# A change to a kernel

A Trainium2 kernel in raw Bass. Each change is traced through the code before it is run; then its result is given, and at the end why.

## The inputs

From the reference program:

~~~python
kernel_name = 'mk_gps_d1_gnn_r8_8db45e'
~~~

The reference program's inputs, by name, type and shape:

~~~text
x: float32 [6250, 512]
src: int32 [100000]
dst: int32 [100000]
L0_gnn_W: float32 [512, 512]
L0_gnn_a_src: float32 [512]
L0_gnn_a_dst: float32 [512]
L0_gnn_bias: float32 [512]
L0_mix_Wqkv: float32 [1536, 512]
L0_mix_temperature: float32 [8, 1, 1]
L0_mix_Wproj: float32 [512, 512]
L0_mix_bproj: float32 [512]
L0_ffn_router_w: float32 [512, 8]
L0_ffn_w1: float32 [8, 512, 256]
L0_ffn_b1: float32 [8, 256]
L0_ffn_w2: float32 [8, 256, 512]
L0_ffn_b2: float32 [8, 512]
L0_ffn_gamma: float32 [8, 512]
L0_ffn_beta: float32 [8, 512]
~~~

## The kernel

This version passes the check below. Parts that the changes do not touch are left out, as marked.

~~~python
from contextlib import ExitStack
import numpy as np
import concourse.bass as bass
from concourse import mybir
F32 = mybir.dt.float32
BF16 = mybir.dt.bfloat16
I32 = mybir.dt.int32
U32 = mybir.dt.uint32
ALU = mybir.AluOpType
ACT = mybir.ActivationFunctionType
AX = mybir.AxisListType
ds = bass.ds
P = 128
N, D, E = 6250, 512, 100000
NT = -(-N // P)
NP = NT * P
# ... lines 17 to 22 left out
ET = EP // P
# ... lines 24 to 28 left out
NE, F = 8, 256
FC = F // P
ST = 2 * N // P + NE
# ... lines 32 to 36 left out
LT = 8
LC = ET // LT
assert LC % 2 == 0 and NT <= LC and LT * NT <= D
VISIT = 65536 // VT + 1
def const_layout():
    parts = {
        "ident": np.eye(P),
# ... lines 44 to 50 stand in the diff
        "ones": np.ones((P, 1)),
        "head_of_row": np.kron(np.eye(2 * KC), np.ones((HD, 1))).reshape(KC, P, 2 * KC).transpose(1, 0, 2).reshape(P, -1),
        "rows_of_head": np.pad(np.kron(np.eye(2 * KC), np.ones((1, HD))), ((0, P - 2 * KC), (0, 0))),
        "ones_row": np.ones((P, P)),
        "minus_half": np.full((P, 1), -0.5),
        "ln_eps": np.full((P, 1), LN_EPS),
        "ffn_eps": np.full((P, 1), FFN_EPS),
        "tile_base": np.arange(P)[:, None] * P,
        "edge_tile_id": np.tile(np.arange(ET), (P, 1)),
# ... lines 60 to 63 left out
    at, out = {}, 0
    for name, a in parts.items():
        at[name] = (out, out + a.shape[1])
        out += a.shape[1]
    return np.concatenate([parts[n] for n in parts], 1).astype(np.float32), at
def tiles(eng, n=NT, r=2):
# ... lines 70 to 74 left out
def tiles_behind(eng, n=NT):
# ... lines 76 to 79 left out
def lagged(eng, n, depth, last=1, r=2):
    at = lambda tau: tuple((tau - k, (tau - k) % r, (tau - k) // r) if 0 <= tau - k < n else None for k in range(depth + 1))
    lo = depth + (n - last - depth) % r
    for tau in range(lo):
        yield at(tau)
    with eng.Fori(0, (n - last - lo) // r) as i:
        for q in range(r):
            yield tuple((r * i + (lo + q - k), (lo + q - k) % r, i + (lo + q - k) // r) for k in range(depth + 1))
    for tau in range(n - last, n + depth):
        yield at(tau)
class Steps:
    def __init__(self, eng, sem, k):
        self.eng, self.sem, self.k, self.base, self.n = eng, sem, k, 0, 0
    def round(self, r):
        assert self.n in (0, self.k), (self.n, self.k)
        self.base, self.n = r * self.k, 0
    def done(self, ins):
        self.n += 1
        ins.then_inc(self.sem, 1)
    def settle(self):
        self.eng.wait_ge(self.sem, self.base + self.n)
def gps_layer(nc, a, out):
    _, at = const_layout()
    dram = lambda name, shape, dt=F32: nc.dram_tensor(name, shape, dt).ap()
# ... lines 104 to 109 left out
    xf_rows = dram("xf_rows", [NP + P, D + NE])
    b2_split = dram("b2_split", [3, NE * D], BF16)
    with ExitStack() as whole:
        def sem(name):
            return whole.enter_context(nc.semaphore(name))
        def sb(scope, name, shape, dt=F32):
            return scope.enter_context(nc.sbuf_tensor(name, shape, dt))
# ... lines 117 to 119 left out
        def hold(eng, s, value):
            name = str(eng.engine)
            if name not in held:
                held[name] = sem(f"held_{len(held)}")
            eng.wait_ge(s, value)
            eng.sem_inc(held[name], 1)
        cst = sb(whole, "cst", list(a["consts"].shape))
        C = {n: cst[:, lo:hi] for n, (lo, hi) in at.items()}
# ... lines 128 to 139 left out
        with ExitStack() as sc:
# ... lines 141 to 146 left out
            wproj_in = sem("wproj_in")
# ... lines 148 to 161 left out
            loaded = sem("setup_loaded")
            ints = sem("setup_ints")
            saved = sem("setup_saved")
            r_loaded = sem("range_loaded")
            tri = sem("range_offsets")
            with ps:
                u_ps = psum(ps, "u_ps")
                off_ps = psum(ps, "off_ps")
                u_done = sem("u_done")
# ... lines 171 to 200 left out
                        nc.tensor.matmul(off_ps[0:NT, 0:1], C["before"][0:NT, 0:NT], rout[:, 1:2],
                                         start=True, stop=True).then_inc(tri, 1)
# ... lines 203 to 261 left out
            with pj:
# ... lines 263 to 268 left out
                with ExitStack() as nm:
# ... lines 270 to 273 left out
                    x_in = [sem(f"x_in{s}") for s in range(XR)]
                    x_free, bn_ready, mv_ready, rstd_ready, xn_ready, T_done, xnT_ready, xnT_kept, e_done, e_kept, ln_kept = (psem("n_" + n) for n in (
                        "x_free", "bn_ready", "mv_ready", "rstd_ready", "xn_ready", "T_done", "xnT_ready", "xnT_kept", "e_done", "e_kept", "ln_kept"))
                    with nc.Block() as block:
# ... lines 278 to 284 left out
                        def _(pool):
                            for t, s, i in tiles(pool, NT, XR):
                                pool.wait_ge(mv_ready, t + 1)
                                pool.wait_ge(ln_kept, t + 1)
                                nc.gpsimd.tensor_tensor(sd[s][:, 0:1], mv[s][:, 1:2], C["ln_eps"], ALU.add).then_inc(rstd_ready, 1)
                                pool.wait_ge(rstd_ready, 2 * t + 1)
                                nc.gpsimd.tensor_tensor(sd[s][:, 1:2], sd[s][:, 0:1], C["minus_half"], ALU.pow).then_inc(rstd_ready, 1)
                        @block.vector
                        def _(dve):
                            dve.sem_inc(ln_kept, XR)
                            dve.sem_inc(T_done, XR)
                            for now, back in lagged(dve, NT, 1, 1, XR):
# ... lines 297 to 303 left out
                                if back:
# ... lines 305 to 308 left out
                                    nc.vector.tensor_scalar(xn[s][:], xb[s][:], mv[s][:, 0:1], sd[s][:, 1:2],
                                                            ALU.subtract, ALU.mult).then_inc(xn_ready, 1)
                                    nc.vector.tensor_scalar(ln_keep[:, ds(t, 1), 0], sd[s][:, 1:2], 1.0, None, ALU.add)
                                    nc.vector.scalar_tensor_tensor(ln_keep[:, ds(t, 1), 1], mv[s][:, 0:1], -1.0, sd[s][:, 1:2],
                                                                   ALU.mult, ALU.mult).then_inc(ln_kept, 1)
# ... lines 314 to 332 left out
                        def _(act):
                            act.sem_inc(xnT_ready, XR)
                            act.sem_inc(e_done, 2)
                            for now, back in lagged(act, NT, 1, 1, XR):
                                if now:
                                    t, s, i = now
                                    act.wait_ge(T_done, t + 1 + XR)
                                    act.wait_ge(xnT_kept, t - 1) if not isinstance(t, int) or t > 1 else None
# ... lines 341 to 352 left out
                hot = [sb(pj, f"hot{s}", [P, LT * P], BF16) for s in (0, 1)]
# ... lines 354 to 360 left out
                lo_in = [sem(f"lo_in{s}") for s in range(4)]
                h_out = [sem(f"h_out{s}") for s in (0, 1)]
                g_in = sem("g_in")
                low_step, fetched, h_done, hb_ready, split = (psem("k_" + n) for n in ("low_step", "fetched", "h_done", "hb_ready", "split"))
                apart, hot_ready, rows_done, rows_free, mask_ready, cols_ready = (psem("k_" + n) for n in (
                    "apart", "hot_ready", "rows_done", "rows_free", "mask_ready", "cols_ready"))
                hot_odd = psem("k_hot_odd")
                with nc.Block() as block:
# ... lines 369 to 440 left out
                    def _(dve):
# ... lines 442 to 444 left out
                        steps = Steps(dve, split, 0)
                        def step(ins):
                            steps.done(ins)
                            steps.settle()
# ... lines 449 to 460 left out
                            nc.vector.tensor_tensor(mask[b][:], cols, C["iota_row"][:, 0:NT].unsqueeze(1).broadcast_to([P, LT, NT]),
                                                    ALU.is_equal).then_inc(mask_ready, 1)
# ... lines 463 to 490 left out
            def load_ranges(eng, t, n):
                _, found = nc.values_load_multi_w_load_instructions(ranges[:, ds(4 * t, 4 * n - 1)], [eng.engine], min_val=-ET, max_val=NT * ET,
# ... lines 493 to 495 left out
            def visit_ranges(eng):
                second = []
                def of(t):
                    if second:
                        return second.pop()
                    both = load_ranges(eng, t, 1 if isinstance(t, int) else 2)
# ... lines 502 to 506 left out
            with ExitStack() as pk:
# ... lines 508 to 531 left out
                pb_in, rest_step, rest_ready = (sem("r_" + n) for n in ("pb_in", "rest_step", "rest_ready"))
                with nc.Block() as block:
# ... lines 534 to 572 left out
                    def _(dve):
# ... lines 574 to 582 left out
                            nc.vector.tensor_scalar(window[:], C["iota_row"], C["tile_start"][:, ds(t, 1)], None, ALU.add).then_inc(win_ready, 1)
# ... lines 584 to 607 left out
                        steps = Steps(dve, fin, 0)
                        steps.n = 1
                        def step(ins):
                            steps.done(ins)
                            steps.settle()
# ... lines 613 to 721 left out
        with ExitStack() as ag:
# ... lines 723 to 750 left out
            rs_step, mixed_ready, part_ready, o_ready, elu_step, x2_step, x2_ready = (sem("a_" + n) for n in (
                "rs_step", "mixed_ready", "part_ready", "o_ready", "elu_step", "x2_step", "x2_ready"))
            bn_ready, mv_ready, var_ready, rstd_ready, nm_ready, xf_ready, T_done, xfT_ready, l_done, l_copied = (sem("a_" + n) for n in (
# ... lines 754 to 756 left out
            with nc.Block() as block:
                @block.sync
                def _(sp):
# ... lines 760 to 766 left out
                    for now, back, _, _, back4, _, back6 in lagged(sp, NT, 6):
# ... lines 768 to 777 left out
                        if back6:
                            t, s, i = back6
                            sp.wait_ge(xf_ready, t + 3)
                            sp.dma_start(xf_rows[ds(t * P, P), 0:D], xf[s][:]).then_inc(xf_out[s], 16)
# ... lines 782 to 797 left out
                def _(pool):
                    range_of = visit_ranges(pool)
                    for now, _, _, back3 in lagged(pool, NT, 3):
                        if now:
                            t, s, i = now
                            first, limit, shift = range_of(t)
                            with pool.Fori(first, limit, VT) as at_tile:
                                v = visit_no(pool, at_tile, shift)
                                for p in range(VT // 2):
                                    pool.wait_ge(idx_ready, VT // 2 * v + p + 1)
                                    hold(pool, row_used, VT * v + 2 * p + 2)
                                    for j in (2 * p, 2 * p + 1):
                                        nc.gpsimd.indirect_dma_start(G[j][:], None, h_rows, bass.IndirectOffsetOnAxis(ap=idx[:, j:j + 1], axis=0)).then_inc(row_in[j], 16)
                        if back3:
# ... lines 812 to 814 left out
                            nc.gpsimd.tensor_tensor(sd[s][:, 0:1], mv[s][:, 1:2], C["ln_eps"], ALU.add).then_inc(var_ready, 1)
                            pool.wait_ge(var_ready, t + 1)
                            nc.gpsimd.tensor_tensor(sd[s][:, 1:2], sd[s][:, 0:1], C["minus_half"], ALU.pow).then_inc(rstd_ready, 1)
                @block.scalar
                def _(act):
                    range_of = visit_ranges(act)
                    act.sem_inc(landed, VT // 2)
                    def widened(t, s):
                        act.wait_ge(inv_ready, t + 2)
                        act.wait_ge(spread_done, t + 1)
                        nc.scalar.copy(wide[s][:].rearrange("p (h d) -> p h d", d=HD), den[:].unsqueeze(2).broadcast_to([P, NH, HD])).then_inc(wide_ready, 1)
                    widened(0, 0)
                    widened(1, 1)
                    for now, _, back2, _, back4, back5, back6 in lagged(act, NT, 6, 3):
# ... lines 829 to 850 left out
                        if back6:
                            t, s, i = back6
                            hold(act, l_done, t + 2)
                            nc.scalar.copy(logits[:, ds(t, 1), :], l_ps[:, 0:NE].unsqueeze(1)).then_inc(l_copied, 1)
# ... lines 855 to 859 left out
                        if back4:
# ... lines 861 to 864 left out
                            nc.scalar.activation(xf[s][:], x2[s][:], ACT.Identity, bias=nm[s][:], scale=sd[s][:, 1:2]).then_inc(xf_ready, 1)
                        if back2:
# ... lines 867 to 869 left out
                            nc.scalar.activation(o[:], mixed[s][:], ACT.Identity, scale=rs[s][:, 0:1]).then_inc(o_ready, 1)
                            act.wait_ge(o_ready, t + 3)
                            nc.scalar.activation(below[:], o[:], ACT.Relu, scale=-1.0).then_inc(elu_step, 1)
                            act.wait_ge(elu_step, 2 * t + 1)
                            nc.scalar.activation(eo[:], below[:], ACT.Exp, scale=-1.0).then_inc(elu_step, 1)
                @block.tensor
                def _(pe):
# ... lines 877 to 886 left out
                    def turn(t):
                        pe.wait_ge(cap_ready, t + 2)
                        hold(pe, inv_ready, t + 1)
                        nc.tensor.transpose(den_ps[:, P:P + NH], capped[:], C["ident"][0:NH, 0:NH]).then_inc(turned, 1)
# ... lines 891 to 896 left out
                    def total(t):
                        pe.wait_ge(total_ready, t + 1)
                        pe.wait_ge(rs_step, 2 * t + 1)
                        nc.tensor.matmul(s_ps[:, 0:1], w_total[:], C["ones"], start=True, stop=True).then_inc(s_done, 1)
                    def visit(v, s, opens):
                        for j in range(VT):
                            pe.wait_ge(w_ready, VT * v + j + 1)
                            pe.wait_ge(row_in[j], 16 * v + 16)
                            nc.tensor.matmul(acc_ps[s][:], W[:, j, :], G[j][:], start=(opens and j == 0), stop=(j == VT - 1),
                                             skip_group_check=True).then_inc(row_used, 1)
# ... lines 907 to 951 left out
                def _(dve):
# ... lines 953 to 972 left out
                    for one in (x2_out, xf_out):
                        for s in (0, 1):
                            dve.sem_inc(one[s], 16)
# ... lines 976 to 979 left out
                    def inverses(t):
                        dve.wait_ge(turned, t + 2)
                        dve.wait_ge(den_done, min(t + 2, NT) if isinstance(t, int) else t + 2)
                        hold(dve, wide_ready, t + 1)
                        nc.vector.reciprocal(den[:], den_ps[:, P:P + NH]).then_inc(inv_ready, 1)
                    def scaled_q(t, s):
                        hold(dve, spread_done, t + 3)
                        hold(dve, y_done, t + 1)
                        nc.vector.tensor_tensor(qd[s][:], qT[:, :, ds(t * P, P)], spread_ps[:].rearrange("p (c k) -> p c k", c=KC), ALU.mult).then_inc(qd_ready, 1)
                    def visit(v, at_tile, opens):
# ... lines 990 to 992 left out
                        for j in range(VT):
# ... lines 994 to 997 left out
                            nc.vector.scalar_tensor_tensor(W[:, j, :], window[:], dst_col[:, ds(at_tile + j, 1)], e_top[:, half, j % HT, :],
                                                           ALU.is_equal, ALU.min).then_inc(w_ready, 1)
# ... lines 1000 to 1010 left out
                    for now, back, back2, back3 in lagged(dve, NT, 3, 3):
                        if now:
                            t, s, i = now
                            first, limit, shift = range_of(t)
                            nc.vector.tensor_scalar(window[:], C["iota_row"], C["tile_start"][:, ds(t, 1)], None, ALU.add).then_inc(window_ready, 1)
# ... lines 1016 to 1053 left out
                        if back:
                            t, s, i = back
                            dve.wait_ge(rs_step, 2 * t + 3)
                            nc.vector.scalar_tensor_tensor(mixed[s][:], own[s][:], w_self[:, ds(t, 1)], acc_ps[s][:], ALU.mult, ALU.add).then_inc(mixed_ready, 1)
# ... lines 1058 to 1070 left out
                        if back3:
# ... lines 1072 to 1074 left out
                            nc.vector.scalar_tensor_tensor(nm[s][:], mv[s][:, 0:1], -1.0, sd[s][:, 1:2], ALU.mult, ALU.mult).then_inc(nm_ready, 1)
        graph.close()
        with ExitStack() as ex:
            w1 = sb(ex, "w1", [P, NE, KC, F])
            w2 = sb(ex, "w2", [P, NE, FC, D])
            b1 = sb(ex, "b1", [P, NE, FC])
            b2_part = sb(ex, "b2_part", [3, NE, D], BF16)
            ones16 = sb(ex, "ones16", [P, P], BF16)
# ... lines 1083 to 1089 stand in the diff
                rest, spare = sb(ro, "rest", [P, NT, NE]), sb(ro, "spare", [P, NT, NE])
                pick = sb(ro, "pick", [P, 2, NT, NE])
                picked_by = sb(ro, "picked_by", [P, NT, NE])
                run = [sb(ro, f"run{s}", [P, NT, NE]) for s in (0, 1)]
                end = [sb(ro, f"end{s}", [P, NE]) for s in (0, 1)]
# ... lines 1095 to 1104 stand in the diff
                b2_nat, b2_left = sb(ro, "b2_nat", [P, NE * D // P]), sb(ro, "b2_left", [P, 2, NE * D // P])
                b2_piece = [sb(ro, f"b2_piece{k}", [P, NE * D // P], BF16) for k in range(3)]
                b2_in, b2_cut = sem("r_b2_in"), sem("r_b2_cut")
# ... lines 1108 to 1116 stand in the diff
                        sp.dma_start(b2_nat[:], a["b2"].rearrange("e (q c) -> (e q) c", c=NE * D // P)).then_inc(b2_in, 16)
                        sp.wait_ge(nobody_ready, 1)
                        sp.dma_start(xf_rows[NP:NP + P, :], nobody[:]).then_inc(kept, 16)
                        sp.dma_start(out[NP:NP + P, :], nobody[:, 0:D]).then_inc(kept, 16)
                        sp.wait_ge(weight_ready, 1)
                        sp.dma_start(xf_rows[0:NP, D:D + NE].rearrange("(t p) e -> p t e", p=P), weight[:]).then_inc(kept, 16)
                        for k in range(3):
                            sp.wait_ge(b2_cut, 2 * k + 1)
                            sp.dma_start(b2_split[k, :].rearrange("(p c) -> p c", p=P), b2_piece[k][:]).then_inc(kept, 16)
                        sp.wait_ge(kept, 96)
                        sp.dma_start(b2_part[:].rearrange("k e d -> k (e d)"), b2_split).then_inc(kept, 16)
# ... lines 1128 to 1166 stand in the diff
                            step(V.tensor_tensor(spare[:], left[:], every_expert(top[:, k, :]), ALU.is_equal))
                            step(V.scalar_tensor_tensor(spare[:], spare[:], -100.0, expert_id, ALU.mult, ALU.add))
                            step(V.tensor_reduce(first[:], spare[:], AX.X, ALU.min))
                            step(V.tensor_scalar(first[:], first[:], 100.0, None, ALU.add))
                            step(V.tensor_tensor(pick[:, k], expert_id, every_expert(first[:]), ALU.is_equal))
                            if k == 0:
                                step(V.scalar_tensor_tensor(rest[:], pick[:, 0], -3e38, logits[:], ALU.mult, ALU.add))
                        V.tensor_tensor(dif[:, 0, :], top[:, 1, :], top[:, 0, :], ALU.subtract).then_inc(dif_ready, 1)
                        for k in (0, 1):
                            step(V.tensor_tensor(pick[:, k], pick[:, k], every_expert(C["real"]), ALU.mult))
                        V.tensor_tensor(picked_by[:], pick[:, 0], pick[:, 1], ALU.add).then_inc(picks_ready, 1)
# ... lines 1178 to 1187 left out
                        dve.wait_ge(exp_ready, 1)
# ... lines 1189 to 1194 left out
                        dve.wait_ge(picks_counted, 1)
# ... lines 1196 to 1212 left out
                        ends = end[eside]
# ... lines 1214 to 1217 left out
                        for k in (0, 1):
                            step(V.tensor_tensor(spare[:], pick[:, k], other[:], ALU.mult))
                            step(V.tensor_reduce(slot_f[:, k, :], spare[:], AX.X, ALU.add))
                        step(V.tensor_tensor(slot_f[:], slot_f[:], C["past_end"].unsqueeze(1).broadcast_to([P, 2, NT]), ALU.add))
                        step(V.tensor_copy(listed_i[:], slot_f[:]))
                        step(V.tensor_scalar(part_i[:], listed_i[:], P.bit_length() - 1, None, ALU.arith_shift_right))
# ... lines 1224 to 1244 stand in the diff
                rows, gate = ring(R8, "xs", [P, D + NE]), ring(R8, "gate", [P, 2])
                IG = R8 // 2
                idx_get, idx_add = ring(2, "idx_get", [P, IG], I32), ring(2, "idx_add", [P, IG], I32)
                w1_now, rowsT, hidT = ring(2, "w1_now", [P, KC, F]), ring(2, "xsT", [P, KC, P]), ring(2, "hidT", [P, FC, P])
                z, zn, y = ring(2, "z", [P, D]), ring(2, "zn", [P, D]), ring(2, "y", [P, D])
                zbn, zmv, zsd, zrn = ring(2, "zbn", [P, 6]), ring(2, "zmv", [P, 2]), ring(2, "zsd", [P, 2]), ring(2, "zrn", [P, 2])
                T_ps, hid_ps, o_ps = ([psum(ep, f"{n}{s}") for s in (0, 1)] for n in ("xT_ps", "hid_ps", "o_ps"))
                rows_in = [sem(f"xs_in{s}") for s in range(R8)]
                get_in, add_in, y_out = ([sem(f"{n}{s}") for s in (0, 1)] for n in ("get_in", "add_in", "y_out"))
                (w1_ready, T_done, T_ready, hid_done, hid_ready, o_done, z0_ready, zbn_ready, zmv_ready,
# ... lines 1255 to 1271 stand in the diff
                    @block.sync
                    def _(sp):
                        for now, _, back2, *_ in lagged(sp, -(-ST // IG), 4):
                            if now:
                                g, s, i = now
                                if not isinstance(g, int) or g >= 2:
                                    for b in range(s * IG, s * IG + IG):
                                        hold(sp, rows_in[b], 16 * i)
                                sp.dma_start(idx_get[s][:], token_of[:, ds(g * IG, IG)]).then_inc(get_in[s], 16)
                            if back2:
                                g, s, i = back2
                                if not isinstance(g, int) or g >= 2:
                                    hold(sp, y_out[1], g * (8 * IG) - 8 * IG)
                                sp.dma_start(idx_add[s][:], token_of[:, ds(g * IG, IG)]).then_inc(add_in[s], 16)
                    @block.gpsimd
                    def _(pool):
                        pool.wait_ge(weights_in, 16 * 5)
                        for now, _, _, _, _, _, _, _, back8, _, back10 in lagged(pool, ST, 10, 1, R8):
                            if now:
                                t, b, i = now
                                if b % IG == 0:
                                    hold(pool, get_in[b // IG], 16 * i + 16)
                                hold(pool, z0_ready, t + 1)
                                nc.gpsimd.indirect_dma_start(rows[b][:], None, xf_rows, bass.IndirectOffsetOnAxis(ap=idx_get[b // IG][:, b % IG:b % IG + 1], axis=0)).then_inc(rows_in[b], 16)
                            if back10:
                                t, b, i = back10
                                s, i2 = halves(b, i)
                                if not isinstance(t, int) or t > 0:
                                    hold(pool, y_out[1 - s], 16 * i2 + 16 * s)
                                if b % IG == 0:
                                    hold(pool, add_in[b // IG], 16 * i + 16)
                                hold(pool, y_ready, t + 3)
                                nc.gpsimd.indirect_dma_start(out, bass.IndirectOffsetOnAxis(ap=idx_add[b // IG][:, b % IG:b % IG + 1], axis=0), y[s][:], None,
                                                             compute_op=ALU.add).then_inc(y_out[s], 16)
                            if back8:
                                t, b, i = back8
                                s = b % 2
                                pool.wait_ge(zmv_ready, t + 1)
                                pool.wait_ge(zrn_ready, t + 1)
                                nc.gpsimd.tensor_tensor(zsd[s][:, 0:1], zmv[s][:, 1:2], C["ffn_eps"], ALU.add).then_inc(zvar_ready, 1)
                                pool.wait_ge(zvar_ready, t + 1)
                                nc.gpsimd.tensor_tensor(zsd[s][:, 1:2], zsd[s][:, 0:1], C["minus_half"], ALU.pow).then_inc(zsd_ready, 1)
                        pool.wait_ge(y_out[0], 16 * (ST // 2 + 1))
                        pool.wait_ge(y_out[1], 16 * (ST // 2))
                    @block.tensor
                    def _(pe):
                        pe.wait_ge(weights_in, 16 * 5)
# ... lines 1319 to 1325 stand in the diff
                                pe.wait_ge(rows_in[b], 16 * i + 16)
                                pe.wait_ge(T_ready, t + 1)
                                for c in range(KC):
                                    last = nc.tensor.transpose(T_ps[s][:, c * P:(c + 1) * P], rows[b][:, c * P:(c + 1) * P], C["ident"])
                                last.then_inc(T_done, 1)
                            if back:
# ... lines 1332 to 1341 left out
                            if back2:
# ... lines 1343 to 1346 left out
                                pe.wait_ge(z0_ready, t - 1 + R8)
# ... lines 1348 to 1351 left out
                                last.then_inc(o_done, 1)
                    @block.scalar
                    def _(act):
                        act.wait_ge(weights_in, 16 * 5)
# ... lines 1356 to 1362 stand in the diff
                                act.wait_ge(T_done, t + 3)
                                act.wait_ge(hid_done, t + 1)
                                nc.scalar.copy(rowsT[s][:].rearrange("p c k -> p (c k)"), T_ps[s][:]).then_inc(T_ready, 1)
                            if back:
                                t, b, i = back
# ... lines 1368 to 1379 left out
                            if back3:
                                t, b, i = back3
                                s = b % 2
                                act.wait_ge(zrn_ready, t + 3)
                                act.wait_ge(y_ready, t + 1)
                                nc.scalar.activation(zn[s][:], z[s][:], ACT.Identity, bias=zrn[s][:, 1:2], scale=zrn[s][:, 0:1]).then_inc(zn_ready, 1)
                    @block.vector
                    def _(dve):
                        dve.wait_ge(weights_in, 16 * 5)
                        dve.sem_inc(z0_ready, R8)
# ... lines 1390 to 1396 stand in the diff
                                new = expert(2)
                                hold(dve, o_done, t + 3)
                                hold(dve, zn_ready, t + 1)
                                nc.vector.tensor_copy(gate[b][:, 0:1], rows[b][:, ds(new + D, 1)])
                                nc.vector.tensor_scalar(gate[b][:, 1:2], rows[b][:, ds(new + D, 1)], -1.0, None, ALU.mult)
                                nc.vector.tensor_tensor(z[s][:], o_ps[s][:], rows[b][:, 0:D], ALU.add).then_inc(z0_ready, 1)
                            if back3:
                                t, b, i = back3
                                s = b % 2
                                dve.wait_ge(zsd_ready, t + 1)
                                dve.wait_ge(zn_ready, t + 1)
                                nc.vector.tensor_tensor(zrn[s][:, 0:1], zsd[s][:, 1:2], gate[b][:, 0:1], ALU.mult)
                                nc.vector.scalar_tensor_tensor(zrn[s][:, 1:2], zmv[s][:, 0:1], zsd[s][:, 1:2], gate[b][:, 1:2],
                                                               ALU.mult, ALU.mult).then_inc(zrn_ready, 1)
                            if back4:
# ... lines 1412 to 1415 left out
                                nc.vector.tensor_tensor(zn[s][:], zn[s][:], of(gamma, old), ALU.mult).then_inc(zg_ready, 1)
                            if back4:
# ... lines 1418 to 1422 left out
                                nc.vector.scalar_tensor_tensor(y[s][:], of(beta, old), gate[b][:, 0:1], zn[s][:], ALU.mult, ALU.add).then_inc(y_ready, 1)
                            if back2:
# ... lines 1425 to 1429 left out
                                nc.vector.bn_aggr(zmv[s][:], zbn[s][:]).then_inc(zmv_ready, 1)
def lay_out(inputs):
    f = lambda n: np.asarray(inputs[n])
    pad = lambda v, n, c: np.concatenate([v, np.full((n - v.shape[0],) + v.shape[1:], c, v.dtype)])
    rows = lambda w: np.ascontiguousarray(w.reshape(-1, P, w.shape[-1]).transpose(1, 0, 2))
# ... lines 1435 to 1461 left out
~~~

## The check

Each version is built for the chip and then run in the instruction-level simulator with its race detector on. The run must end, and the outputs must be finite and agree with the reference within bounds. A version can fail by a data race, a semaphore race, a deadlock, NaN or inf, wrong values, a read of memory that it has not written, or a refusal by the build. The simulator fills memory that was never written with NaN and refuses most reads of bytes that still belong to an earlier tile.

## Change 1, to the kernel above

~~~diff
--- before.py
+++ after.py
@@ -44,7 +44,7 @@
         "iota_row": np.tile(np.arange(P), (P, 1)),
         "iota_col": np.arange(P)[:, None],
         "minus_col": -np.arange(P)[:, None],
-        "node_no": np.arange(NT)[None, :] * P + np.arange(P)[:, None] + 1,
+        "row_no": np.arange(P)[:, None] + 1,
         "nobody": NP + np.arange(P)[:, None] + 1,
         "tile_start": np.tile(np.arange(NT) * P, (P, 1)),
         "same_head": np.kron(np.eye(2), np.ones((64, 64))),
@@ -1083,7 +1083,9 @@
             gamma = sb(ex, "gamma", [P, NE, D])
             beta = sb(ex, "beta", [P, NE, D])
             token_of = sb(ex, "token_of", [P, P], I32)
-            expert_of = sb(ex, "expert_of", [1, ST], I32)
+            PK = 8
+            packs = -(-(ST + 4) // PK) + 1
+            expert_pack = sb(ex, "expert_pack", [1, packs], I32)
             weights_in = sem("expert_weights_in")
             with ExitStack() as ro:
                 top, first, dif = sb(ro, "top_logit", [P, 2, NT]), sb(ro, "first", [P, NT]), sb(ro, "dif", [P, 2, NT])
@@ -1095,10 +1097,13 @@
                 filled, filled_i = sb(ro, "filled", [P, NE]), sb(ro, "filled_i", [P, NE], I32)
                 start = sb(ro, "start_of", [P, NE])
                 slot_f, listed_i, part_i = sb(ro, "slot_f", [P, 2, NT]), sb(ro, "listed_i", [P, 2, NT], I32), sb(ro, "part_i", [P, 2, NT], I32)
-                hi, lo = sb(ro, "slot_hi", [P, 2, NT]), sb(ro, "slot_lo", [P, 2, NT])
-                at_or_past, owner = sb(ro, "at_or_past", [1, ST, NE]), sb(ro, "owner", [1, ST])
-                hot_hi, hot_lo = ([sb(ro, f"{n}{k}", [P, P]) for k in (0, 1)] for n in ("hot_hi", "hot_lo"))
-                zero16 = sb(ro, "zero16", [P, P], BF16)
+                hi, lo = sb(ro, "slot_hi", [P, 2, NT], BF16), sb(ro, "slot_lo", [P, 2, NT], BF16)
+                iota16 = sb(ro, "iota16", [P, P], BF16)
+                at_or_past, owner, packed = sb(ro, "at_or_past", [1, packs * PK, NE]), sb(ro, "owner", [1, packs, PK]), sb(ro, "packed", [1, packs])
+                QT = 7
+                assert NT % QT == 0 and NT < P
+                hot_lo, hot_hi = ([sb(ro, f"{n}{b}", [P, 2, QT, w], BF16) for b in (0, 1)] for n, w in (("hot_lo", P), ("hot_hi", ST)))
+                named = [sb(ro, f"named{b}", [P, 2, QT, 2, ST], BF16) for b in (0, 1)]
                 gates = sb(ro, "gates", [P, 2, NT])
                 weight = sb(ro, "weight", [P, NT, NE])
                 nobody = sb(ro, "nobody", [P, D + NE])
@@ -1108,9 +1113,9 @@
                 unlisted, token_f = sb(ro, "unlisted", [P, P]), sb(ro, "token_f", [P, P])
                 ahead_ps, count_ps, token_ps = psum(ro, "ahead_ps"), psum(ro, "count_ps"), psum(ro, "token_ps")
                 weight_ready, nobody_ready, kept = sem("r_weight_ready"), sem("r_nobody_ready"), sem("r_kept")
-                r_step, dif_ready, exp_ready, picks_ready, picks_counted, hot_ready, hot_used, zero_ready, tokens_done = (
-                    sem("r_" + n) for n in ("step", "dif_ready", "exp_ready", "picks_ready", "picks_counted", "hot_ready", "hot_used",
-                                            "zero_ready", "tokens_done"))
+                r_step, dif_ready, exp_ready, picks_ready, picks_counted, lo_ready, hi_ready, row_named, tile_named, hot_used = (
+                    sem("r_" + n) for n in ("step", "dif_ready", "exp_ready", "picks_ready", "picks_counted", "lo_ready", "hi_ready", "row_named",
+                                            "tile_named", "hot_used"))
                 with nc.Block() as block:
                     @block.sync
                     def _(sp):
@@ -1128,39 +1133,57 @@
                         sp.wait_ge(kept, 112)
                     @block.gpsimd
                     def _(pool):
-                        nc.gpsimd.memset(zero16[:], 0.0).then_inc(zero_ready, 1)
+                        nc.gpsimd.memset(nobody[:], 0.0).then_inc(nobody_ready, 1)
                         nc.gpsimd.memset(ones16[:], 1.0)
-                        nc.gpsimd.memset(nobody[:], 0.0).then_inc(nobody_ready, 1)
                         for dst, src in ((w1[:], a["w1"]), (w2[:], a["w2"]), (b1[:], a["b1"]),
                                          (gamma[:], a["gamma"].partition_broadcast(P)), (beta[:], a["beta"].partition_broadcast(P))):
                             nc.gpsimd.dma_start(dst, src).then_inc(weights_in, 16)
+                        for c in range(NT // QT):
+                            b = c % 2
+                            pool.wait_ge(hi_ready, c + 1)
+                            if c >= 2:
+                                pool.wait_ge(hot_used, c - 1)
+                            for k in (0, 1):
+                                last = nc.gpsimd.tensor_scalar(named[b][:, k, :, 0, :], hot_hi[b][:, k], C["row_no"], None, ALU.mult)
+                            last.then_inc(row_named, 1)
                     @block.scalar
                     def _(act):
                         act.wait_ge(dif_ready, 1)
                         nc.scalar.activation(dif[:, 1, :], dif[:, 0, :], ACT.Exp).then_inc(exp_ready, 1)
+                        for c in range(NT // QT):
+                            b = c % 2
+                            act.wait_ge(hi_ready, c + 1)
+                            if c >= 2:
+                                act.wait_ge(hot_used, c - 1)
+                            for j in range(QT):
+                                last = nc.scalar.activation(named[b][:, :, j, 1, :], hot_hi[b][:, :, j, :], ACT.Copy, scale=float(c * QT + j))
+                            last.then_inc(tile_named, 1)
                     @block.tensor
                     def _(pe):
                         flat = lambda v: v.rearrange("p t e -> p (t e)")
                         pe.wait_ge(picks_ready, 1)
                         nc.tensor.matmul(ahead_ps[:, 0:NT * NE], C["before"], flat(picked_by[:]), start=True, stop=True)
                         nc.tensor.matmul(count_ps[:, 0:NT * NE], C["ones_row"], flat(picked_by[:]), start=True, stop=True).then_inc(picks_counted, 1)
-                        pe.wait_ge(zero_ready, 1)
-                        nc.tensor.matmul(token_ps[:, 0:P], zero16[:], zero16[:], start=True, stop=False, skip_group_check=True)
-                        with pe.Fori(0, NT) as t:
+                        for c in range(NT // QT):
+                            b = c % 2
+                            pe.wait_ge(lo_ready, c + 1)
+                            pe.wait_ge(row_named, c + 1)
+                            pe.wait_ge(tile_named, c + 1)
                             for k in (0, 1):
-                                pe.wait_ge(hot_ready, 2 * t + k + 1)
-                                nc.tensor.matmul(token_ps[:, 0:P], hot_lo[k][:], hot_hi[k][:], start=False, stop=False, skip_group_check=True).then_inc(hot_used, 1)
-                        nc.tensor.matmul(token_ps[:, 0:P], zero16[:], zero16[:], start=False, stop=True, skip_group_check=True).then_inc(tokens_done, 1)
+                                for j in range(QT):
+                                    last = nc.tensor.matmul(token_ps[:, 0:2 * ST], hot_lo[b][:, k, j, :], named[b][:, k, j].rearrange("p o s -> p (o s)"),
+                                                            start=(c + k + j == 0), stop=(c == NT // QT - 1 and k == 1 and j == QT - 1))
+                            last.then_inc(hot_used, 1)
                     @block.vector
                     def _(dve):
                         steps = Steps(dve, r_step, 0)
-                        dve.sem_inc(hot_used, 2)
                         def step(ins):
                             steps.done(ins)
                             steps.settle()
                         every_expert = lambda v: v.unsqueeze(2).broadcast_to([P, NT, NE])
                         every_tile = lambda v: v.unsqueeze(1).broadcast_to([P, NT, NE])
                         V = nc.vector
+                        step(V.tensor_copy(iota16[:], C["iota_row"]))
                         expert_id = every_tile(C["iota_row"][:, 0:NE])
                         for k, left in ((0, logits), (1, rest)):
                             step(V.tensor_reduce(top[:, k, :], left[:], AX.X, ALU.max))
@@ -1224,21 +1247,32 @@
                         step(V.tensor_copy(hi[:], part_i[:]))
                         step(V.tensor_scalar(part_i[:], listed_i[:], P - 1, None, ALU.bitwise_and))
                         step(V.tensor_copy(lo[:], part_i[:]))
-                        step(V.tensor_tensor(at_or_past[:], C["iota_row"][0:1, 0:ST].unsqueeze(2).broadcast_to([1, ST, NE]),
-                                             ends[0:1, :].unsqueeze(1).broadcast_to([1, ST, NE]), ALU.is_ge))
-                        step(V.tensor_reduce(owner[:], at_or_past[:], AX.X, ALU.add))
-                        step(V.tensor_scalar(owner[:], owner[:], float(NE - 1), None, ALU.min))
-                        step(V.tensor_copy(expert_of[:], owner[:]))
-                        with dve.Fori(0, NT) as t:
-                            for k in (0, 1):
-                                dve.wait_ge(hot_used, 2 * t + k + 1)
-                                V.tensor_scalar(hot_hi[k][:], C["iota_row"], hi[:, k, ds(t, 1)], None, ALU.is_equal)
-                                V.tensor_scalar(hot_lo[k][:], C["iota_row"], lo[:, k, ds(t, 1)], C["node_no"][:, ds(t, 1)],
-                                                ALU.is_equal, ALU.mult).then_inc(hot_ready, 1)
-                        dve.wait_ge(tokens_done, 1)
-                        step(V.tensor_scalar(unlisted[:], token_ps[:, 0:P], 0.0, C["nobody"], ALU.is_equal, ALU.mult))
-                        step(V.scalar_tensor_tensor(token_f[:], token_ps[:, 0:P], -1.0, unlisted[:], ALU.add, ALU.add))
-                        step(V.tensor_copy(token_of[:], token_f[:]))
+                        for c in range(NT // QT):
+                            b = c % 2
+                            if c >= 2:
+                                dve.wait_ge(row_named, c - 1)
+                                dve.wait_ge(tile_named, c - 1)
+                                dve.wait_ge(hot_used, c - 1)
+                            for hot, of, w, ready in ((hot_hi, hi, ST, hi_ready), (hot_lo, lo, P, lo_ready)):
+                                for k in (0, 1):
+                                    last = V.tensor_tensor(hot[b][:, k], iota16[:, 0:w].unsqueeze(1).broadcast_to([P, QT, w]),
+                                                           of[:, k, c * QT:(c + 1) * QT].unsqueeze(2).broadcast_to([P, QT, w]), ALU.is_equal)
+                                last.then_inc(ready, 1)
+                        flat = owner[:].rearrange("o g k -> o (g k)")
+                        step(V.tensor_scalar(filled[:], ends[:], 4.0, None, ALU.add))
+                        step(V.tensor_tensor(at_or_past[:], C["iota_row"][0:1, 0:packs * PK].unsqueeze(2).broadcast_to([1, packs * PK, NE]),
+                                             filled[0:1, :].unsqueeze(1).broadcast_to([1, packs * PK, NE]), ALU.is_ge))
+                        step(V.tensor_reduce(flat, at_or_past[:], AX.X, ALU.add))
+                        step(V.tensor_scalar(flat, flat, float(NE - 1), None, ALU.min))
+                        step(V.tensor_copy(packed[:], owner[:, :, 0]))
+                        for k in range(1, PK):
+                            step(V.scalar_tensor_tensor(packed[:], owner[:, :, k], float(NE ** k), packed[:], ALU.mult, ALU.add))
+                        step(V.tensor_copy(expert_pack[:], packed[:]))
+                        dve.wait_ge(hot_used, NT // QT)
+                        step(V.tensor_scalar(unlisted[:, 0:ST], token_ps[:, 0:ST], 0.0, C["nobody"], ALU.is_equal, ALU.mult))
+                        step(V.scalar_tensor_tensor(token_f[:, 0:ST], token_ps[:, 0:ST], -1.0, unlisted[:, 0:ST], ALU.add, ALU.add))
+                        step(V.scalar_tensor_tensor(token_f[:, 0:ST], token_ps[:, ST:2 * ST], float(P), token_f[:, 0:ST], ALU.mult, ALU.add))
+                        step(V.tensor_copy(token_of[:, 0:ST], token_f[:, 0:ST]))
             with ExitStack() as ep:
                 ring = lambda n, name, shape, dt=F32: [sb(ep, f"{name}{s}", shape, dt) for s in range(n)]
                 R8 = 8
@@ -1255,17 +1289,19 @@
                  zvar_ready, zsd_ready, zrn_ready, zn_ready, zg_ready, y_ready) = (sem("e_" + n) for n in (
                      "w1_ready", "T_done", "T_ready", "hid_done", "hid_ready", "o_done", "z0_ready", "zbn_ready", "zmv_ready",
                      "zvar_ready", "zsd_ready", "zrn_ready", "zn_ready", "zg_ready", "y_ready"))
-                def with_experts(eng, steps, behind, ahead):
-                    assert (ST - 1) % R8 == 0 and R8 % 4 == 0
+                def with_experts(eng, steps):
+                    assert (ST - 1) % R8 == 0 and R8 == PK
+                    found = None
                     for n, lags in enumerate(steps):
                         k = next(k for k, one in enumerate(lags) if one)
                         tau = lags[k][0] + k
-                        if n % 4 == 0:
-                            lo, hi = (max(0, tau - behind), min(ST - 1, tau + ahead)) if isinstance(tau, int) else (tau - behind, tau + ahead)
-                            count = hi - lo + 1 if isinstance(tau, int) else behind + ahead + 1
-                            skipped = lo - tau + behind if isinstance(tau, int) else 0
-                            _, found = nc.values_load_multi_w_load_instructions(expert_of[:, ds(lo, count)], [eng.engine], min_val=0, max_val=NE - 1)
-                        yield (lambda back, n=n % 4, at=behind - skipped, found=found: found[n - back + at]), lags
+                        if n % PK == 0:
+                            j = tau // PK if isinstance(tau, int) else lags[k][2] + (lags[k][1] + k) // PK
+                            _, found = nc.values_load_multi_w_load_instructions(expert_pack[:, ds(j, 2)], [eng.engine], min_val=0, max_val=NE ** PK - 1)
+                        def expert(back, at=n % PK + 4, both=found):
+                            one = both[(at - back) // PK] >> (at - back) % PK * (NE.bit_length() - 1)
+                            return nc.s_assert_within(one & (NE - 1), 0, NE - 1)
+                        yield expert, lags
                 def halves(s, i):
                     return s % 2, R8 // 2 * i + s // 2
                 with nc.Block() as block:
@@ -1319,7 +1355,7 @@
                         pe.sem_inc(hid_done, 2)
                         pe.sem_inc(T_done, 2)
                         pe.sem_inc(o_done, 2)
-                        for expert, (now, back, back2) in with_experts(pe, lagged(pe, ST, 2, 1, R8), 2, 1):
+                        for expert, (now, back, back2) in with_experts(pe, lagged(pe, ST, 2, 1, R8)):
                             if now:
                                 t, b, i = now
                                 s = b % 2
@@ -1356,7 +1392,7 @@
                         act.sem_inc(T_ready, 2)
                         act.sem_inc(hid_ready, 2)
                         act.sem_inc(zn_ready, 2)
-                        for expert, (now, back, _, back3) in with_experts(act, lagged(act, ST, 3, 1, R8), 1, 3):
+                        for expert, (now, back, _, back3) in with_experts(act, lagged(act, ST, 3, 1, R8)):
                             if now:
                                 t, b, i = now
                                 s = b % 2
@@ -1390,7 +1426,7 @@
                         dve.sem_inc(zrn_ready, 2)
                         dve.sem_inc(y_ready, 2)
                         of = lambda v, e: v[:, ds(e, 1), :].rearrange("p o d -> p (o d)")
-                        for expert, (_, _, back2, back3, back4) in with_experts(dve, lagged(dve, ST, 4, 1, R8), 4, 1):
+                        for expert, (_, _, back2, back3, back4) in with_experts(dve, lagged(dve, ST, 4, 1, R8)):
                             if back2:
                                 t, b, i = back2
                                 s = b % 2
~~~

### Trace

1. The diff, hunk by hunk.
- Hunk 1: constant `node_no` [P, NT] becomes `row_no` [P, 1], value p+1.
- Hunk 2: `expert_of` becomes `expert_pack` [1, packs] I32, with PK = 8.
- Hunk 3: `hi` and `lo` turn BF16; new `iota16`, `packed`, `named[b]`; `hot_lo`, `hot_hi`, `at_or_past` and `owner` are reshaped; `zero16` goes.
- Hunk 4: `hot_ready`, `zero_ready`, `tokens_done` go; `lo_ready`, `hi_ready`, `row_named`, `tile_named` come.
- Hunk 5: Pool and ACT fill `named`; PE accumulates into `token_ps[:, 0:2*ST]`; DVE loses the pre-increment of `hot_used` and copies `iota16`.
- Hunk 6: DVE builds one-hots in chunks, packs experts, and forms `token_of[:, 0:ST]`.
- Hunk 7: `with_experts` loads two packed words and shifts.
- Hunks 8 to 10: three callers lose arguments.

2. Numbers. NT = 49 and NP = 6272. ST = 12500 // 128 + 8 = 105, so (ST−1) % 8 = 0 holds. packs = ceil(109/8) + 1 = 15, and packs·PK = 120 ≤ 128 columns of `iota_row`. There are 7 chunks. The matmul output is 210 fp32, inside one bank.

3. Is `token_of` written wherever it is read? The old line was `step(V.tensor_copy(token_of[:], token_f[:]))`, all 128 columns. The new line is `step(V.tensor_copy(token_of[:, 0:ST], token_f[:, 0:ST]))`, columns 0 to 104. The readers are unchanged: `lagged(sp, -(-ST // IG), 4)` with IG = 4 gives n = 27 groups, and `sp.dma_start(idx_get[s][:], token_of[:, ds(g * IG, IG)])`.
- In `lagged`, lo = 4 + (27−1−4) % 2 = 4. The Fori covers tau 4 to 25, and the tail runs tau 26 to 30.
- g = 0 reads columns 0:4, g = 13 reads 52:56, g = 25 reads 100:104, all written.
- At tau = 26, `now` has g = 26 as an int and reads 104:108. Columns 105, 106 and 107 lie inside the [P, P] tensor, but are outside the new copy.
- `idx_add` reads the same columns at tau = 28.

The other printed uses of `token_of` are its allocation and these two DMAs. The diff adds no fill, and the old code needed none because its copy was full. The bytes sit in the `ex` scope, allocated after `graph.close()`, so they are either unwritten or still an earlier tile's. Pool consumes only column 0 of that last group (t = 104, b = 0), so the indices used are sound, but the DMA itself reads 128 × 3 words that `token_of` never received. This happens on every schedule.

4. Do the chunk waits close? All increments are one per chunk.
- c = 0 and 1: DVE writes `hot_*[b]` with no wait, each buffer for the first time. `hi`, `lo` and `iota16` were settled by `step`.
- c = 2 (b = 0): DVE waits `row_named ≥ 1`, `tile_named ≥ 1`, `hot_used ≥ 1`, the three readers of chunk 0. Pool and ACT wait `hi_ready ≥ 3` and `hot_used ≥ 1` before overwriting `named[0]`. PE waits for 3 on `lo_ready`, `row_named`, `tile_named`.
- c = 6 (b = 0): DVE waits for 5, the finish of chunk 4. The final `dve.wait_ge(hot_used, NT // QT)` needs 7, and PE gives exactly 7 now that the pre-increment of 2 is gone.

Each wait looks to a lower chunk or an upstream stage, so there is no cycle. Each semaphore has a single incrementing engine.

5. Does an increment on `last` cover the earlier instructions of a group? The Trainium skill, in "TensorE: Matmul & The Clock Gate", states that matmuls finish in program order, which closes `hot_used`. For DVE, ACT and Pool the queues are FIFO and the instructions within a group write disjoint slices, but the Trainium skill does not say outright that they complete in order. This stays a possible race report, not a certain one. Pool writes `named[..., 0, :]` and ACT `named[..., 1, :]`, distinct bytes interleaved in runs of 105 bf16.

6. Waits lost with removed blocks. `zero_ready` guarded `zero16` only. `tokens_done` is replaced by `hot_used ≥ 7`. The opening zero matmul is replaced by `start=(c + k + j == 0)`, which covers all 128 partitions and the same 210 columns that later matmuls add to. `token_ps` is read by DVE only after the last matmul. The memset of `ones16` now follows the `nobody_ready` increment; its readers are in the later block, and those lines are left out.

7. Is `filled` safe to overwrite? `filled[:] = ends + 4` is a same-engine step after the slot computation. Lines 1196 to 1217, its earlier users, are left out; they precede it on DVE.

8. Token values. Integers up to 256 are exact in bf16, which covers `lo` ≤ 127, row numbers ≤ 128 and tile numbers ≤ 48. A padded row's `hi` carries `past_end`, whose value is left out; it is meant to match nothing below 105. Take node tile 20, row 5: the first half holds 6, the second 20, and token = 6 − 1 + 128·20 = 2565, as before. An empty slot at partition p gives 0 − 1 + NP + p + 1 = NP + p, again the old value.

9. Packing. Entry m holds min(7, count of ends+4 ≤ m), the owner of tile m−4. The largest word is 8^8 − 1 = 2^24 − 1, exact in fp32.
- PE, depth 2: lo = 2 + 102 % 8 = 8. ACT: 3 + 101 % 8 = 8. DVE: 4 + 100 % 8 = 8. The emitted n therefore agrees with tau modulo 8: 8 head steps, 8 loop steps, then the tail from tau = 104 at n = 16.
- In the loop with q = 0, k = 0: `lags[0]` is (8i+8, 0, i+1), so j = i+1 = tau // 8.
- In the tail j = 13 and words 13 and 14 are read; both exist.
- `at − back` runs from 0 (n%8 = 0, back 4) to 11 (n%8 = 7, back 0), below 16. Entry 8j + n%8 + 4 − back is tile tau − back. At tau = 11, back 2: at − back = 5, word 1, shift 15, tile 9.

Precedence gives `((at − back) % PK) * 3` as the shift. The calls on PE and ACT are left out.

10. Legality and space. Pool touches SBUF only. ACT scales by an immediate. Each DVE read of `token_ps` has one PSUM tensor input. bf16 slices start at even byte addresses, as element alignment in the Trainium skill's "SBUF — State Buffer" requires. New bytes per partition: `hot_lo` 7168, `hot_hi` 5880, `named` 11760, about 25 KB against 98 KB of weights plus `gamma` and `beta` at 32 KB; the full total cannot be formed. Whether the builder takes `>>` and `&` on loaded values, the Trainium skill does not say.

11. Weighing. Semaphore counts, token arithmetic and packing close. A race report in step 5 or a build refusal in step 10 is possible but rests on no printed line. The fault of step 3 is certain: the `idx_get` DMA for g = 26 reads `token_of[:, 104:108]`, of which three columns are no longer written. The data is integer and unused, so a silent pass needs the simulator to let that read through; with SBUF reused from earlier phases it should refuse. The forecast is a failure by a read of unwritten or stale memory near the end of the expert block.

Verdict before the run: it reads memory that it has not written, or goes out of bounds (chance of passing: 10 in 100).

### Result

The version read memory that it had not written, or went out of bounds.

~~~text
RuntimeError: Attempt to read data for sbuf tensor token_of (id: 148) accessed memory that's potentially conflicting with
  - es_col (line 116, 
~~~

## Trying a fix

Step 3 found it. The message names `token_of` (id 148) as read; `es_col`, with line 116, is the conflicting tensor, and the text is cut there. Columns 105 to 107 need a settled write before both index DMAs; one `ST:P` fill serves `idx_get` and `idx_add`.

~~~diff
--- before.py
+++ after.py
@@ -1274,4 +1274,5 @@
                         step(V.scalar_tensor_tensor(token_f[:, 0:ST], token_ps[:, ST:2 * ST], float(P), token_f[:, 0:ST], ALU.mult, ALU.add))
                         step(V.tensor_copy(token_of[:, 0:ST], token_f[:, 0:ST]))
+                        step(V.tensor_copy(token_of[:, ST:P], C["iota_row"][:, ST:P]))
             with ExitStack() as ep:
                 ring = lambda n, name, shape, dt=F32: [sb(ep, f"{name}{s}", shape, dt) for s in range(n)]
~~~

The two copies write all 128 columns of `token_of`, so the last group's read of 104:108 is covered. The filler is a finite integer below 128 and no gather or scatter uses it. `step` adds one increment and settles it, and no space is added. The failing read comes late, at g = 26, so most of the expert block had probably run; a wrong value or a race in the final tiles could still be hidden. Chance of passing: 88 in 100.

The patched version passed the check.

The run confirms that the fill stops the refusal and that no later fault shows; the patched version was not run on a chip. Both index DMAs now find written words in every column. No gather or scatter uses the added columns, so the patch changes no index that the kernel uses and only quiets the check. It gives up no overlap between engines that the code shows, and every part of the change stays. The cost is one more settled copy on DVE. No other printed reader of `token_of` needs mending.

## Why change 1 failed

The rule is that most reads of bytes that still belong to an earlier tile are refused, this DMA's among them, whether or not the data is used later. Before the change, `V.tensor_copy(token_of[:], token_f[:])` filled all 128 columns, so the rounded-up last group was protected. By the code, only the checker objects: the read stays inside the tensor, and Pool's last tile, t = 104 with b = 0, uses column 0 of each index buffer alone (not run on a chip).

The trace in hindsight. Step 3 decided it, by the right cause, and its counts hold. Step 10 has one false figure, "98 KB of weights plus `gamma` and `beta` at 32 KB": `w1` and `w2` take 65,536 bytes per partition if KC = 4 (its definition is left out), and 98,304 is reached only with `gamma` and `beta` included. Steps 6, 7, 8 and 9 leaned on left-out lines: the readers of `ones16`, the users of `filled`, `past_end`, and the left-out calls of `expert`. The run started, so the build accepted the space and the `>>` and `&`. The patched version keeps step 5's increments on `last` and passed without a race report, which settles nothing about the chip.

To carry over. When a change narrows the write of a buffer to its used width, run every unchanged reader to its last trip, above all one that reads fixed-size groups with a rounded-up count such as `-(-ST // IG)`, and compare its top column with the new write.
